# Reordering of the attention pipeline on the scalar, tensor and vector engines in the second cross-attention layer

A Trainium2 kernel in raw Bass, reviewed for correctness before it was run.

## The reference

~~~python
import numpy as np
import jax
import jax.numpy as jnp
def _softmax(x, axis=-1):
    return jax.nn.softmax(x, axis=axis)
def _gelu(x):
    return jax.nn.gelu(x, approximate=True)
def _silu(x):
    return jax.nn.silu(x)
def _sigmoid(x):
    return jax.nn.sigmoid(x)
def _layernorm(x, axis=-1, eps=1e-05):
    m = jnp.mean(x, axis=axis, keepdims=True)
    v = jnp.var(x, axis=axis, keepdims=True)
    return (x - m) / jnp.sqrt(v + eps)
def _scatter_add(tgt, idx, src, axis=0):
    return tgt.at[idx].add(src)
def _segment_sum(src, seg, n):
    return jax.ops.segment_sum(src, seg, n)
kernel_name = 'mk_flamingo_gated_d2_seqx_r8_961d6b'
def setup_inputs(seed: int=0):
    np.random.seed(seed)
    _w = jnp.asarray
    def _rec_inputs():
        import jax
        import jax.numpy as jnp
        _rk = jax.random.key(seed)
        x = -0.0003929 + 0.9999 * jax.random.normal(jax.random.fold_in(_rk, 1), (16, 128, 128), jnp.float32)
        _lenS = 128 - jax.random.randint(jax.random.fold_in(_rk, 7), (16,), 0, max(1, 128 // 4) + 1, jnp.int32)
        _lenS2 = 128 - jax.random.randint(jax.random.fold_in(_rk, 8), (16,), 0, max(1, 128 // 4) + 1, jnp.int32)
        _ctx_768P = jax.random.normal(jax.random.fold_in(_rk, 11), (16, 16, 96), jnp.float32)
        _ctx_768c = jax.random.dirichlet(jax.random.fold_in(_rk, 511), 0.3 * jnp.ones((16,), jnp.float32), (16, 128))
        _ctx_768t = jnp.einsum('bsk,bkd->bsd', _ctx_768c, _ctx_768P)
        _ctx_768t = _ctx_768t * jax.lax.rsqrt(jnp.mean(jnp.square(_ctx_768t)) + 1e-12) * 0.953939
        ctx_768 = -7.36909e-05 + 0.999899 * (_ctx_768t + 0.3 * jax.random.normal(jax.random.fold_in(_rk, 611), (16, 128, 96), jnp.float32))
        _validS = jnp.arange(128)[None, :] < _lenS[:, None]
        _validS2 = jnp.arange(128)[None, :] < _lenS2[:, None]
        _causal = jnp.tril(jnp.ones((128, 128), dtype=bool))
        mask_BxS2_bf1 = jnp.ones((16, 128), dtype=bool)
        _g = jax.random.normal(jax.random.fold_in(_rk, 9001), (2, 2), jnp.float32)
        _g = jnp.sign(_g) * jnp.maximum(jnp.abs(_g), 1.0) + (_g == 0) * 1.0
        g_xattn = _g[0]
        g_ffn = _g[1]
        return (x, ctx_768, mask_BxS2_bf1, g_xattn, g_ffn)
    x, ctx_768, mask_BxS2_bf1, g_xattn, g_ffn = _rec_inputs()
    def _L0_xattn_setup():
        import jax, jax.numpy as jnp
        import numpy as np
        EPS = 1e-08
        key = jax.random.key(seed)
        kv, kt, k1, k2, k3, k4 = jax.random.split(key, 6)
        B, S = (16, 128)
        VD, TD, H = (128, 96, 64)
        visual_features = jax.random.normal(kv, (B, S, VD), dtype=jnp.float32)
        text_features = jax.random.normal(kt, (B, S, TD), dtype=jnp.float32)
        Wv = jax.random.normal(k1, (H, VD), dtype=jnp.float32) * (1.0 / np.sqrt(VD))
        bv = jax.random.normal(k2, (H,), dtype=jnp.float32) * 0.01
        Wt = jax.random.normal(k3, (H, TD), dtype=jnp.float32) * (1.0 / np.sqrt(TD))
        bt = jax.random.normal(k4, (H,), dtype=jnp.float32) * 0.01
        return {'visual_features': visual_features, 'text_features': text_features, 'Wv': Wv, 'bv': bv, 'Wt': Wt, 'bt': bt}
    _L0_xattn_all = _L0_xattn_setup()
    _L0_xattn_in = {k: v for k, v in _L0_xattn_all.items() if k in ('Wv', 'bv', 'Wt', 'bt')}
    del _L0_xattn_all
    def _L0_ffn_setup():
        import jax, jax.numpy as jnp
        import numpy as np
        HIDDEN = 128
        INNER = 512
        def _weight_quant(w):
            scale = 1.0 / jnp.clip(jnp.mean(jnp.abs(w)), 1e-05)
            wq = jnp.clip(jnp.round(w * scale), -1.0, 1.0) / scale
            return w + jax.lax.stop_gradient(wq - w)
        def _act_quant(x):
            scale = 127.0 / jnp.clip(jnp.max(jnp.abs(x), axis=-1, keepdims=True), 1e-05)
            xq = jnp.clip(jnp.round(x * scale), -128.0, 127.0) / scale
            return x + jax.lax.stop_gradient(xq - x)
        def _bitlinear(x, w):
            return jnp.einsum('bsi,oi->bso', _act_quant(x), _weight_quant(w))
        key = jax.random.key(seed)
        k0, k1, k2, k3 = jax.random.split(key, 4)
        x = jax.random.normal(k0, (4, 256, HIDDEN), dtype=jnp.float32)
        w_gate = jax.random.normal(k1, (INNER, HIDDEN), dtype=jnp.float32) / np.sqrt(HIDDEN)
        w_up = jax.random.normal(k2, (INNER, HIDDEN), dtype=jnp.float32) / np.sqrt(HIDDEN)
        w_down = jax.random.normal(k3, (HIDDEN, INNER), dtype=jnp.float32) / np.sqrt(INNER)
        return {'x': x, 'w_gate': w_gate, 'w_up': w_up, 'w_down': w_down}
    _L0_ffn_all = _L0_ffn_setup()
    _L0_ffn_in = {k: v for k, v in _L0_ffn_all.items() if k in ('w_gate', 'w_up', 'w_down')}
    del _L0_ffn_all
    def _L1_xattn_setup():
        import jax, jax.numpy as jnp
        import numpy as np
        import math
        B, N, M = (4, 128, 128)
        DIM, CTX_DIM = (128, 96)
        HEADS, DIM_HEAD = (16, 64)
        INNER = HEADS * DIM_HEAD
        def layer_norm(t, g, eps=1e-05):
            mean = jnp.mean(t, axis=-1, keepdims=True)
            var = jnp.mean((t - mean) ** 2, axis=-1, keepdims=True)
            return (t - mean) * jax.lax.rsqrt(var + eps) * g
        key = jax.random.key(seed)
        ks = jax.random.split(key, 8)
        return {'x': jax.random.normal(ks[0], (B, N, DIM), jnp.float32), 'context': jax.random.normal(ks[1], (B, M, CTX_DIM), jnp.float32), 'mask': jnp.ones((B, M), dtype=bool), 'g_norm': jnp.ones((DIM,), jnp.float32), 'null_kv': jax.random.normal(ks[2], (2, DIM_HEAD), jnp.float32), 'Wq': jax.random.normal(ks[3], (DIM, INNER), jnp.float32) * DIM ** (-0.5), 'Wkv': jax.random.normal(ks[4], (CTX_DIM, 2 * INNER), jnp.float32) * CTX_DIM ** (-0.5), 'Wout': jax.random.normal(ks[5], (INNER, DIM), jnp.float32) * INNER ** (-0.5), 'g_out': jnp.ones((DIM,), jnp.float32)}
    _L1_xattn_all = _L1_xattn_setup()
    _L1_xattn_in = {k: v for k, v in _L1_xattn_all.items() if k in ('g_norm', 'null_kv', 'Wq', 'Wkv', 'Wout', 'g_out')}
    del _L1_xattn_all
    def _L1_ffn_setup():
        import jax, jax.numpy as jnp
        import numpy as np
        QMAX = 127.0
        def _ste_round(v):
            return v + jax.lax.stop_gradient(jnp.round(v) - v)
        def _act_fake_quant(x, clip_factor):
            scale = jax.nn.sigmoid(clip_factor) * jnp.max(jnp.abs(x)) / QMAX
            return jnp.clip(_ste_round(x / scale), -QMAX - 1.0, QMAX) * scale
        def _weight_fake_quant(w):
            scale = jnp.max(jnp.abs(w), axis=1, keepdims=True) / QMAX
            return jnp.clip(_ste_round(w / scale), -QMAX - 1.0, QMAX) * scale
        key = jax.random.key(seed)
        k1, k2, k3, k4 = jax.random.split(key, 4)
        B, S, H, I = (8, 1024, 128, 352)
        return {'x': jax.random.normal(k1, (B, S, H), dtype=jnp.float32), 'clip_x': jnp.full((1,), 4.0, dtype=jnp.float32), 'clip_down': jnp.full((1,), 4.0, dtype=jnp.float32), 'w_gate': jax.random.normal(k2, (I, H), dtype=jnp.float32) * 0.02, 'w_up': jax.random.normal(k3, (I, H), dtype=jnp.float32) * 0.02, 'w_down': jax.random.normal(k4, (H, I), dtype=jnp.float32) * 0.02}
    _L1_ffn_all = _L1_ffn_setup()
    _L1_ffn_in = {k: v for k, v in _L1_ffn_all.items() if k in ('clip_x', 'clip_down', 'w_gate', 'w_up', 'w_down')}
    del _L1_ffn_all
    return {'x': x, 'ctx_768': ctx_768, 'mask_BxS2_bf1': mask_BxS2_bf1, 'g_xattn': g_xattn, 'g_ffn': g_ffn, 'L0_xattn_Wv': _L0_xattn_in['Wv'], 'L0_xattn_bv': _L0_xattn_in['bv'], 'L0_xattn_Wt': _L0_xattn_in['Wt'], 'L0_xattn_bt': _L0_xattn_in['bt'], 'L0_ffn_w_gate': _L0_ffn_in['w_gate'], 'L0_ffn_w_up': _L0_ffn_in['w_up'], 'L0_ffn_w_down': _L0_ffn_in['w_down'], 'L1_xattn_g_norm': _L1_xattn_in['g_norm'], 'L1_xattn_null_kv': _L1_xattn_in['null_kv'], 'L1_xattn_Wq': _L1_xattn_in['Wq'], 'L1_xattn_Wkv': _L1_xattn_in['Wkv'], 'L1_xattn_Wout': _L1_xattn_in['Wout'], 'L1_xattn_g_out': _L1_xattn_in['g_out'], 'L1_ffn_clip_x': _L1_ffn_in['clip_x'], 'L1_ffn_clip_down': _L1_ffn_in['clip_down'], 'L1_ffn_w_gate': _L1_ffn_in['w_gate'], 'L1_ffn_w_up': _L1_ffn_in['w_up'], 'L1_ffn_w_down': _L1_ffn_in['w_down']}
def reference(x, ctx_768, mask_BxS2_bf1, g_xattn, g_ffn, L0_xattn_Wv, L0_xattn_bv, L0_xattn_Wt, L0_xattn_bt, L0_ffn_w_gate, L0_ffn_w_up, L0_ffn_w_down, L1_xattn_g_norm, L1_xattn_null_kv, L1_xattn_Wq, L1_xattn_Wkv, L1_xattn_Wout, L1_xattn_g_out, L1_ffn_clip_x, L1_ffn_clip_down, L1_ffn_w_gate, L1_ffn_w_up, L1_ffn_w_down):
    import jax
    import jax.numpy as jnp
    def _L0_xattn_ref(visual_features, text_features, Wv, bv, Wt, bt):
        import jax, jax.numpy as jnp
        import numpy as np
        EPS = 1e-08
        v = jnp.einsum('bsd,hd->bsh', visual_features, Wv) + bv
        t = jnp.einsum('bsd,hd->bsh', text_features, Wt) + bt
        dots = jnp.einsum('bih,bjh->bij', v, t)
        vn = jnp.linalg.norm(v, axis=-1)
        tn = jnp.linalg.norm(t, axis=-1)
        denom = jnp.maximum(vn[:, :, None] * tn[:, None, :], EPS)
        return dots / denom
    def _L0_ffn_ref(x, w_gate, w_up, w_down):
        import jax, jax.numpy as jnp
        import numpy as np
        HIDDEN = 128
        INNER = 512
        def _weight_quant(w):
            scale = 1.0 / jnp.clip(jnp.mean(jnp.abs(w)), 1e-05)
            wq = jnp.clip(jnp.round(w * scale), -1.0, 1.0) / scale
            return w + jax.lax.stop_gradient(wq - w)
        def _act_quant(x):
            scale = 127.0 / jnp.clip(jnp.max(jnp.abs(x), axis=-1, keepdims=True), 1e-05)
            xq = jnp.clip(jnp.round(x * scale), -128.0, 127.0) / scale
            return x + jax.lax.stop_gradient(xq - x)
        def _bitlinear(x, w):
            return jnp.einsum('bsi,oi->bso', _act_quant(x), _weight_quant(w))
        gate = jax.nn.silu(_bitlinear(x, w_gate))
        up = _bitlinear(x, w_up)
        return _bitlinear(gate * up, w_down)
    def _L1_xattn_ref(x, context, mask, g_norm, null_kv, Wq, Wkv, Wout, g_out):
        import jax, jax.numpy as jnp
        import numpy as np
        import math
        B, N, M = (4, 128, 128)
        DIM, CTX_DIM = (128, 96)
        HEADS, DIM_HEAD = (16, 64)
        INNER = HEADS * DIM_HEAD
        def layer_norm(t, g, eps=1e-05):
            mean = jnp.mean(t, axis=-1, keepdims=True)
            var = jnp.mean((t - mean) ** 2, axis=-1, keepdims=True)
            return (t - mean) * jax.lax.rsqrt(var + eps) * g
        b = x.shape[0]
        scale = DIM_HEAD ** (-0.5)
        sqrt_scale = math.sqrt(scale)
        x = layer_norm(x, g_norm)
        q = x @ Wq
        kv = context @ Wkv
        k, v = jnp.split(kv, 2, axis=-1)
        def to_heads(t):
            return t.reshape(b, t.shape[1], HEADS, DIM_HEAD).transpose(0, 2, 1, 3)
        q, k, v = (to_heads(q), to_heads(k), to_heads(v))
        nk = jnp.broadcast_to(null_kv[0], (b, HEADS, 1, DIM_HEAD))
        nv = jnp.broadcast_to(null_kv[1], (b, HEADS, 1, DIM_HEAD))
        k = jnp.concatenate([nk, k], axis=2)
        v = jnp.concatenate([nv, v], axis=2)
        q = q * sqrt_scale
        k = k * sqrt_scale
        sim = jnp.einsum('bhid,bhjd->bhij', q, k)
        max_neg = -jnp.finfo(sim.dtype).max
        full_mask = jnp.pad(mask, ((0, 0), (1, 0)), constant_values=True)
        sim = jnp.where(full_mask[:, None, None, :], sim, max_neg)
        attn = jax.nn.softmax(sim.astype(jnp.float32), axis=-1).astype(sim.dtype)
        out = jnp.einsum('bhij,bhjd->bhid', attn, v)
        out = out.transpose(0, 2, 1, 3).reshape(b, -1, INNER)
        out = out @ Wout
        return layer_norm(out, g_out)
    def _L1_ffn_ref(x, clip_x, clip_down, w_gate, w_up, w_down):
        import jax, jax.numpy as jnp
        import numpy as np
        QMAX = 127.0
        def _ste_round(v):
            return v + jax.lax.stop_gradient(jnp.round(v) - v)
        def _act_fake_quant(x, clip_factor):
            scale = jax.nn.sigmoid(clip_factor) * jnp.max(jnp.abs(x)) / QMAX
            return jnp.clip(_ste_round(x / scale), -QMAX - 1.0, QMAX) * scale
        def _weight_fake_quant(w):
            scale = jnp.max(jnp.abs(w), axis=1, keepdims=True) / QMAX
            return jnp.clip(_ste_round(w / scale), -QMAX - 1.0, QMAX) * scale
        xq = _act_fake_quant(x, clip_x[0])
        gate = jnp.einsum('bsh,ih->bsi', xq, _weight_fake_quant(w_gate))
        up = jnp.einsum('bsh,ih->bsi', xq, _weight_fake_quant(w_up))
        h = _act_fake_quant(jax.nn.silu(gate) * up, clip_down[0])
        return jnp.einsum('bsi,hi->bsh', h, _weight_fake_quant(w_down))
    x = x + jnp.tanh(g_xattn[0]) * _L0_xattn_ref(_layernorm(x, axis=-1), ctx_768, L0_xattn_Wv, L0_xattn_bv, L0_xattn_Wt, L0_xattn_bt)
    x = x + jnp.tanh(g_ffn[0]) * _L0_ffn_ref(_layernorm(x, axis=-1), L0_ffn_w_gate, L0_ffn_w_up, L0_ffn_w_down)
    x = x + jnp.tanh(g_xattn[1]) * _L1_xattn_ref(_layernorm(x, axis=-1), ctx_768, mask_BxS2_bf1, L1_xattn_g_norm, L1_xattn_null_kv, L1_xattn_Wq, L1_xattn_Wkv, L1_xattn_Wout, L1_xattn_g_out)
    x = x + jnp.tanh(g_ffn[1]) * _L1_ffn_ref(_layernorm(x, axis=-1), L1_ffn_clip_x, L1_ffn_clip_down, L1_ffn_w_gate, L1_ffn_w_up, L1_ffn_w_down)
    return x
_drawn_inputs = setup_inputs
def setup_inputs(seed=0):
    import zlib
    import numpy as np
    out = dict(_drawn_inputs(seed))
    spreads = {'g_ffn': (-1.0, 0.6), 'L1_xattn_g_norm': (1.0, 0.2), 'L1_xattn_g_out': (1.0, 0.2)}
    factors = {'L0_xattn_bv': 8.0,
     'L0_xattn_bt': 8.0,
     'L1_ffn_w_gate': 8.0,
     'L1_ffn_w_up': 8.0,
     'L1_ffn_w_down': 8.0}
    for name, (base, spread) in spreads.items():
        noise = np.random.default_rng([zlib.crc32(name.encode()), seed]).standard_normal(out[name].shape)
        drawn = base * np.exp(spread * noise) if base else spread * noise
        out[name] = jnp.asarray(drawn.astype(out[name].dtype))
    for name, factor in factors.items():
        out[name] = (out[name] * factor).astype(out[name].dtype)
    return out
~~~

## The kernel before

This version passed the check below.

Parts that the change does not touch are left out, as marked.

~~~python
from contextlib import ExitStack
import concourse.bass as bass
from concourse import mybir
ALU = mybir.AluOpType
ACT = mybir.ActivationFunctionType
AX_X = mybir.AxisListType.X
AX_XY = mybir.AxisListType.XY
F32 = mybir.dt.float32
F32R = mybir.dt.float32r
BF16 = mybir.dt.bfloat16
U8 = mybir.dt.uint8
MAGIC = 12582912.0
LN_EPS = 1e-5
COS_EPS = 1e-8
SCALE_FLOOR = 1e-5
QMAX = 127.0
class Signal:
    def __init__(self, sem, per=0, start=0):
        self.sem, self.per, self.start = sem, per, start
    def at(self, k, turn=0):
        return turn * self.per + (k + self.start)
def flamingo_kernel(nc, x, ctx_in, mask, g_xattn, g_ffn, wv0, bv0, wt0, bt0, wg0, wu0, wd0, g_norm, null_kv,
                    wq, wkv, wout, g_out, clip_x, clip_down, wg1, wu1, wd1, out):
    B, S, D = x.shape
    CD = ctx_in.shape[2]
    H0 = wv0.shape[0]
    I0 = wg0.shape[0]
    INNER = wq.shape[1]
    DH = null_kv.shape[1]
    NH = INNER // DH
    I1 = wg1.shape[0]
    P = 128
    assert S == P and D == P and 2 * DH == P
    G = 4
    NG = B // G
    T = G * S
    C0 = I0 // P
    NCH = INNER // P
    HPU = 4
    UPT = 2 * NH // HPU
    NPAIR = B // 2
    K1 = S + 1
    NS = UPT * NPAIR
# ... lines 44 to 46 left out
    SMALL_LOADS = 8
    W1_LOADS = 5
    SETUP_V = 17
    ATT_SCALE = float(DH) ** -0.5
    assert DH == 64
    es = ExitStack()
    with es:
        def sb(name, shape, dt=F32):
            return es.enter_context(nc.sbuf_tensor(name, shape, dt))
        def signal(name, per=0, start=None):
            if start is None:
                start = 1 if per else 0
            return Signal(es.enter_context(nc.semaphore(name)), per, start)
        psum = es.enter_context(nc.psum_tensor("psum", [P, 8, 512], F32))
        bank = [psum[:, n, :] for n in range(8)]
        gu_bank = [(bank[5], bank[6]), (bank[4], bank[2])]
        X = sb("X", [P, B, D])
        KT = sb("KT", [P, NCH, B * K1])
        KTb = KT[:, :, :].rearrange("p c (b t) -> p c b t", b=B)
        V = sb("V", [P, B, NH, DH])
# ... lines 67 to 100 left out
        with ExitStack() as early:
            wv_hi, wv_lo = (early.enter_context(nc.sbuf_tensor(n, [P, INNER], F32R))[:, :] for n in ("wv_hi", "wv_lo"))
# ... lines 103 to 113 left out
        FREE_EARLY = 7700 - NCH * 2 * S - 4 * 2 * S - 4
# ... lines 115 to 165 left out
        XN = KT[:, 0, 0:B * D].rearrange("p (b d) -> p b d", b=B)
# ... lines 167 to 247 left out
        NKV = NCH + 2 * G
        kv_done, kv_out = per_group("kv_done", NKV), per_group("kv_out", NKV)
        third_in, third_out = sig("third_in"), sig("third_out")
        THIRD = (("cm", 0), ("xn", 0), ("v", 0), ("cm", 1), ("xn", 1), ("v", 1), ("xn", 2), ("u", 0), ("v", 2),
# ... lines 252 to 282 left out
        RPP = UPT // 2
        NR = NS // 2
        NT = NR // 2
        Y_AT, Y_STATS_AT, Y_AGGR_AT, RSTD_Y_AT, X3_AT = 9, 10, 11, 11, 12
        X_STATS_AT, X_AGGR_AT, RSTD_X_AT, XN4_AT, GM_AT = 13, 14, 14, 15, 17
        SPLIT_AT = 4
# ... lines 289 to 291 left out
        def pair_at(m, at):
            t, k = divmod(m - at, RPP)
            return t if k == 0 and 0 <= t < NPAIR else None
        def q_round(r):
            return divmod(r, RPP) if RPP <= r < NR else None
        def q_count(t, hg):
            return RPP * t + hg + 1
        def in_rounds(r):
            return 0 <= r < NR
        def column(h, j):
            return (j % 2) * HPU + 2 * h + j // 2
# ... lines 303 to 361 left out
        def _(pool):
# ... lines 363 to 508 left out
            pool.wait_ge(setup_a.sem, setup_a.at(9))
            def pair_work(m):
                if 9 <= m < 21 and m % 2 == 1:
                    down_weights((m - 9) // 2)
# ... lines 513 to 524 left out
                if t is not None and t + 2 < NPAIR:
                    split_x(t + 2)
            for M in range(NT + 1):
                for k in range(2):
                    for n in range(4 * (M - 1) + 2 * k, 4 * (M - 1) + 2 * k + 2):
                        if 0 <= n < NS - 1:
                            normalise(n)
                    pair_work(2 * M + k)
            rstd_x(NPAIR - 3)
            rstd_y(NPAIR - 2)
# ... lines 535 to 538 left out
            for f in range(1, NG):
# ... lines 540 to 544 left out
                pool.tensor_scalar(uds[f % 2], uds[f % 2], MAGIC + QMAX, MAGIC - QMAX - 1.0, ALU.min,
                                   ALU.max).then_inc(d_up.sem, 1)
            for f in range(1, NG):
                pool.wait_ge(d_copy.sem, d_copy.at(f))
# ... lines 549 to 551 left out
        def _(act):
# ... lines 553 to 776 left out
            h_quantised(2, 0)
            kv_evac(43)
            h_quantised(2, 1)
            h_quantised(2, 2)
            kv_evac(44)
            u_evac(3)
            h_quantised(2, 3)
            kv_evac(45)
            x_evac(1)
            silu(3, 0)
            for k in range(46, 48):
                kv_evac(k)
            silu(3, 1)
            kv_evac(48)
            silu(3, 2)
            for k in range(49, 51):
                kv_evac(k)
            silu(3, 3)
            kv_evac(51)
            act.activation(table_out[:, :], tg[:, 0:1], ACT.Exp)
            for k in range(52, 54):
                kv_evac(k)
            x_evac(2)
            kv_evac(54)
            wq_high()
            kv_evac(55)
            h_quantised(3, 0)
            h_quantised(3, 1)
            kv_evac(56)
            h_quantised(3, 2)
            kv_evac(57)
            h_quantised(3, 3)
            for k in range(58, 64):
                kv_evac(k)
            q_evac(0, bank[0])
            q_evac(1, bank[1])
            x_evac(3)
            q_evac(2, bank[0])
            q_evac(3, bank[1])
            def o_evac(r):
                act.wait_ge(ot_done.sem, ot_done.at(2 * r + 2))
                if r >= 2:
                    act.wait_ge(wo_done.sem, wo_done.at(2 * r - 2))
                act.activation(oT[r % 2], bank[4 + r % 2], ACT.Identity, bias=nv_col[:, 0:1]).then_inc(ot_out.sem, 1)
            def y_evac(t):
                act.wait_ge(wo_done.sem, wo_done.at(UPT * (t + 1)))
                if t > 0:
                    act.wait_ge(x3_done.sem, x3_done.at(t))
                act.activation(yS.rearrange("p b d -> p (b d)"), bank[7][:, 0:2 * D], ACT.Copy).then_inc(y_out.sem, 1)
            def q_round_evac(t, hg):
                act.wait_ge(q_done.sem, q_done.at(q_count(t, hg)))
                act.wait_ge(sim_done.sem, sim_done.at(2 * (RPP * (t - 1) + hg) + 2))
                act.activation(qT[:, 2 * hg:2 * hg + 2, :], bank[6].rearrange("p (c t) -> p c t", c=2),
                               ACT.Copy).then_inc(q_out.sem, 1)
            def exponents(n):
                r, h = divmod(n, 2)
                act.wait_ge(max_done.sem, max_done.at(r + 1))
                if h == 0:
                    act.activation(null_exp[r % 2][:, :], nmx[r % 2][:, :], ACT.Exp)
                if n >= 5:
                    act.wait_ge(pt_done.sem, pt_done.at(n - 4))
                for j in range(HPU):
                    at, col = 2 * h + j // 2, column(h, j)
                    ins = act.activation(Sx[n % 5][:, j, :], bank[2 * (r % 2) + j % 2][:, at * S:(at + 1) * S], ACT.Exp,
                                         bias=nmx[r % 2][:, col:col + 1], accum_out=key_sum[r % 2][:, col:col + 1])
                ins.then_inc(exp_done.sem, 1)
            for M in range(NT + 1):
                for k in range(2):
                    n = 4 * (M - 1)
                    if n >= 0:
                        exponents(n + k)
                    if q_round(2 * M + k):
                        q_round_evac(*q_round(2 * M + k))
                if M >= 1:
                    exponents(n + 2)
                    exponents(n + 3)
                for r in (2 * M - 4, 2 * M - 3):
                    if in_rounds(r):
                        o_evac(r)
                t = pair_at(2 * M + 1, Y_AT)
                if t is not None and M < NT:
                    y_evac(t)
            act.wait_ge(pt_done.sem, pt_done.at(NS))
            act.wait_ge(ot_done.sem, ot_done.at(NS - 4))
            act.activation(PTs[(NS - 1) % 4], bank[2], ACT.Copy).then_inc(pt_last.sem, 1)
            y_evac(NPAIR - 2)
            o_evac(NR - 2)
            o_evac(NR - 1)
            def x_quantised(f):
                act.wait_ge(d_tr.sem, d_tr.at(f + 1))
                if f >= 2:
                    act.wait_ge(d_gu.sem, d_gu.at(NC1 * (f - 1)))
                act.activation(xq1[f % 2], bank[(0, 7)[f % 2]], ACT.Identity, bias=-MAGIC).then_inc(d_xq.sem, 1)
            act.activation(table_out[:, :], tg[:, 0:1], ACT.Silu)
            x_quantised(0)
            x_quantised(1)
            act.wait_ge(gmax_v.sem, gmax_v.at(5))
            for f in range(NG):
                for c in range(NC1):
                    n = NC1 * f + c
                    act.wait_ge(d_gu.sem, d_gu.at(n + 1))
                    if f == 2 or f > 2 and c < NC1 - 1:
                        act.wait_ge(d_h.sem, d_h.at(by_vector(f - 2, c)))
                    elif f > 2:
                        act.wait_ge(d_hp.sem, d_hp.at(f - 2))
                    act.activation(sg1[f % 2][:, c, :], bank[1 + 2 * c], ACT.Silu,
                                   scale=dq1[:, 0, c:c + 1]).then_inc(d_silu.sem, 1)
                    if c == 0 and 1 <= f < NG - 1:
                        x_quantised(f + 1)
                    if c == NC1 - 1 and f > 0:
                        act.activation(up_c[f % 2], bank[2 + 2 * c], ACT.Copy).then_inc(d_copy.sem, 1)
            act.wait_ge(gmax_v.sem, gmax_v.at(10))
            for g in range(NG):
                if g >= 2:
                    act.wait_ge(e_cl.sem, e_cl.at(2 * (g - 1)))
                w = T // 2 if g < 2 else T
                for at in range(0, T, w):
                    for c in range(NC1):
                        act.activation(uh[g % 2][:, c, at:at + w], Hh[:, c, g * T + at:g * T + at + w], ACT.Identity,
                                       bias=MAGIC, scale=sxu[:, c:c + 1]).then_inc(e_u.sem, 1)
        @block.tensor
        def _(pe):
            def transpose(dst, src):
                m = src.shape[0]
                return pe.transpose(dst, src, ident[0:m, 0:m])
            def product3(dst, a_hi, a_lo, b_hi, b_lo):
                pe.matmul(dst, a_hi, b_hi, start=True, stop=False)
                pe.matmul(dst, a_hi, b_lo, start=False, stop=False)
                return pe.matmul(dst, a_lo, b_hi, start=False, stop=True)
            def keep_clock(dst, n):
                for _ in range(n):
                    pe.matmul(dst[:, 0:P], ident[:, :], ident[:, :], start=True, stop=True)
            def keep_clock_long(dst, n):
                for _ in range(n):
                    pe.matmul(dst[:, 0:I1], wgT1[:, 0:P], wuT1[:, 0:I1], start=True, stop=True)
            pe.wait_ge(ident_ready.sem, ident_ready.at(1))
            keep_clock(bank[7], 9)
            pe.wait_ge(ld_l0.sem, ld_l0.at(32))
            pe.wait_ge(setup_v.sem, setup_v.at(2))
            transpose(bank[1][:, 0:B], mask_f).then_inc(setup_t.sem, 1)
            transpose(bank[3][:, 0:H0], wL0[0:H0, :])
            transpose(bank[3][0:CD, H0:2 * H0], wT0[0:H0, :]).then_inc(setup_t.sem, 1)
            def weight_sums():
                pe.wait_ge(setup_v.sem, setup_v.at(4))
                pe.matmul(bank[4][:, 4:4 + B], ones[:, :], not_mcol[:, :], start=True, stop=True)
                pe.matmul(bank[4][:, 0:3], ones[:, :], ms0[:, 0:3], start=True, stop=True).then_inc(setup_t.sem, 1)
            def ternary_transposes():
                pe.wait_ge(setup_v.sem, setup_v.at(8))
                for n in range(3):
                    for c in range(C0):
# ... lines 927 to 1076 left out
            def dots(s):
# ... lines 1078 to 1083 left out
                for c in range(2):
                    both = (bank[2].rearrange("p (h c t) -> p h c t", h=2, c=2)[:, :, c, :],
                            t_sb.rearrange("p (h c t) -> p h c t", h=2, c=2)[:, :, c, :])
                    ins = pe.matmul(both[0], v_sb[:, c * S:(c + 1) * S], both[1], start=True, stop=True)
                ins.then_inc(dots_done.sem, 1)
            def spread_norms(s):
# ... lines 1090 to 1284 left out
                    pe.wait_ge(exp_done.sem, exp_done.at(NS - 2 if n < NS - 1 else NS))
                elif r % 2 == 1:
                    pe.wait_ge(pt_out.sem, pt_out.at(n - 1))
                elif r >= 2:
                    pe.wait_ge(ot_out.sem, ot_out.at(r - 1 + h))
                for j in range(HPU):
                    ins = transpose(p_bank(n)[:, j * S:(j + 1) * S], Sx[n % 5][:, j, :])
                ins.then_inc(pt_done.sem, 1)
            def values(n):
                b, hg = unit(n)
                r, h = divmod(n, 2)
                if n < NS - 1:
                    pe.wait_ge(pt_out.sem, pt_out.at(n + 1))
                else:
                    pe.wait_ge(pt_last.sem, pt_last.at(1))
                if r >= NR - 2:
                    pe.wait_ge(ot_out.sem, ot_out.at(r - 1))
                elif r % 2 == 0:
                    pe.wait_ge(pt_out.sem, pt_out.at(2 * r + 3))
                else:
                    pe.wait_ge(pt_out.sem, pt_out.at(2 * r + 2))
                for j in range(HPU):
                    rows = slice(DH * (j % 2), DH * (j % 2) + DH)
                    at = h * 2 * S + (j // 2) * S
                    ins = pe.matmul(bank[4 + r % 2][rows, at:at + S], V[:, b, HPU * hg + j, :],
                                    PTs[n % 4][:, j * S:(j + 1) * S], start=True, stop=True)
                ins.then_inc(ot_done.sem, 1)
            def out_proj(m, h):
                t, hg = divmod(m, RPP)
                pe.wait_ge(ot_out.sem, ot_out.at(m + 1))
                if hg == 0:
                    if t == 0:
                        pe.wait_ge(ld_wo2.sem, ld_wo2.at(16))
                    elif t < NPAIR - 1:
                        pe.wait_ge(y_out.sem, y_out.at(t))
                    else:
                        pe.wait_ge(exp_done.sem, exp_done.at(NS))
                for j in range(2):
                    at = (2 * h + j) * S
                    ins = pe.matmul(bank[7 if t < NPAIR - 1 else 3][:, h * D:(h + 1) * D], oT[m % 2][:, at:at + S], wo[:, 2 * hg + j, :],
                                    start=(hg == 0 and h == 0 and j == 0), stop=(hg == RPP - 1 and j == 1),
                                    skip_group_check=True)
                ins.then_inc(wo_done.sem, 1)
            pe.wait_ge(third_out.sem, third_out.at(len(THIRD)))
            pe.wait_ge(x2_ready.sem, x2_ready.at(0, NG))
            pe.wait_ge(h_ready.sem, h_ready.at(0, NG))
            pe.wait_ge(hqT_ready.sem, hqT_ready.at(0, NG))
            def both(stage, r):
                if in_rounds(r):
                    for h in range(2):
                        stage(r, h)
            def round_transposes(r, h):
                p_transposes(2 * r + h)
            def round_values(r, h):
                values(2 * r + h)
            def round_scores(r, h):
                if r > 0:
                    scores(2 * r + h)
            def queries(r):
                if q_round(r):
                    t, hg = q_round(r)
                    pe.wait_ge(xs_ready.sem, xs_ready.at(t + 1))
                    pe.wait_ge(q_out.sem, q_out.at(q_count(t, hg) - 1))
                    for c in range(2):
                        ins = q_proj(t, 2 * hg + c, bank[6][:, c * 2 * S:(c + 1) * 2 * S])
                    ins.then_inc(q_done.sem, 1)
            for M in range(NT + 1):
                both(round_transposes, 2 * M - 4)
                queries(2 * M)
                both(out_proj, 2 * M - 6)
                both(round_transposes, 2 * M - 3)
                queries(2 * M + 1)
                both(out_proj, 2 * M - 5)
                if M == NT:
                    p_transposes(NS - 4)
                both(round_values, 2 * M - 4)
                both(round_values, 2 * M - 3)
                both(round_scores, 2 * M)
                both(round_scores, 2 * M + 1)
            p_transposes(NS - 3)
            p_transposes(NS - 2)
            both(out_proj, NR - 4)
            p_transposes(NS - 1)
            both(out_proj, NR - 3)
            both(round_values, NR - 2)
            both(round_values, NR - 1)
            both(out_proj, NR - 2)
            both(out_proj, NR - 1)
            def global_max(n):
                pe.wait_ge(gmax_v.sem, gmax_v.at(1 + 5 * n))
                pe.matmul(bank[7][:, 0:P], g1[:, n:n + 1].to_broadcast([P, P]), ident[:, :], start=True,
                          stop=True).then_inc(gmax_t.sem, 1)
            keep_clock_long(bank[6], 33)
            global_max(0)
            keep_clock_long(bank[6], 9)
            def x_transposes(f):
                if f > 0:
                    pe.wait_ge(d_up.sem, d_up.at(2 * f))
                if f >= 2:
                    pe.wait_ge(d_xq.sem, d_xq.at(f - 1))
                for b in range(G):
                    if f == 0 and b % 2 == 0:
                        pe.wait_ge(d_u.sem, d_u.at(3 + b // 2))
                    ins = transpose(bank[(0, 7)[f % 2]][:, b * S:(b + 1) * S], uds[f % 2][:, b, :])
                ins.then_inc(d_tr.sem, 1)
            x_transposes(0)
            for f in range(NG):
                if f + 1 < NG:
                    x_transposes(f + 1)
                pe.wait_ge(d_xq.sem, d_xq.at(f + 1))
                for c in range(NC1):
                    if f == 1 or f > 1 and c < NC1 - 1:
                        pe.wait_ge(d_h.sem, d_h.at(by_vector(f - 1, c)))
                    elif f > 1:
                        pe.wait_ge(d_copy.sem, d_copy.at(f - 1))
                    pe.matmul(bank[1 + 2 * c], wgT1[:, c * P:(c + 1) * P], xq1[f % 2], start=True, stop=True)
                    pe.matmul(bank[2 + 2 * c], wuT1[:, c * P:(c + 1) * P], xq1[f % 2], start=True,
                              stop=True).then_inc(d_gu.sem, 1)
            keep_clock_long(bank[0], 26)
            global_max(1)
            keep_clock_long(bank[0], 12)
            pe.wait_ge(wd_terms.sem, wd_terms.at(6))
            for g in range(NG):
                if g >= 2:
                    pe.wait_ge(e_hq.sem, e_hq.at(g + 3))
                for b in range(G):
                    if g < 2 and b % 2 == 0:
                        pe.wait_ge(e_hq.sem, e_hq.at(2 * g + b // 2 + 1))
                    for c, (a, m) in enumerate(CHUNKS1):
                        for k, w in enumerate((wdT1, wd_mid, wd_low)):
                            ins = pe.matmul(bank[g][:, b * D:(b + 1) * D], hq1[g % 2][0:m, c, b * S:(b + 1) * S],
                                            w[0:m, c, :], start=(c == 0 and k == 0), stop=(c == NC1 - 1 and k == 2))
                ins.then_inc(e_down.sem, 1)
        @block.vector
        def _(dve):
            for k in range(2):
                dve.memset(w1[k][96:P, 2 * P:3 * P], 1.0)
                dve.memset((wgT1, wuT1)[k][:, I1:I1P], 0.0)
            dve.memset(hgm[:, :], 0.0).then_inc(setup_v.sem, 1)
            for h in range(2):
                mine, other = slice(H0 * h, H0 * h + H0), slice(H0 * (1 - h), H0 * (1 - h) + H0)
                dve.memset(halves[mine, h, :], 1.0)
                dve.memset(halves[other, h, :], 0.0)
                dve.memset(t_sb[other, h * 2 * S:(h + 1) * 2 * S], 0.0).then_inc(halves_ready.sem, 1)
            dve.wait_ge(ld_mask.sem, ld_mask.at(16))
            dve.tensor_copy(mask_f, mask_u8).then_inc(setup_v.sem, 1)
# ... lines 1431 to 1443 left out
            def ternary_weights():
                dve.wait_ge(setup_t.sem, setup_t.at(3))
                dve.tensor_scalar(masked[:, :], bank[4][:, 4:4 + B], -1.0, 1.0, ALU.mult, ALU.add)
                dve.tensor_scalar(ms0[:, 3:6], bank[4][:, 0:3], 1.0 / (I0 * D), SCALE_FLOOR, ALU.mult,
                                  ALU.max).then_inc(setup_v.sem, 1)
                dve.wait_ge(setup_v.sem, setup_v.at(5))
                dve.reciprocal(ms0[:, 0:3], ms0[:, 3:6]).then_inc(setup_v.sem, 1)
# ... lines 1451 to 1455 left out
                for k in range(3):
                    ins = dve.tensor_scalar(w0[k], w0[k], -1.0, MAGIC, ALU.max, ALU.add)
                ins.then_inc(setup_v.sem, 1)
            def gated_mean():
# ... lines 1460 to 1467 left out
            def int8_weights():
                dve.wait_ge(ld_w1.sem, ld_w1.at(16 * W1_LOADS))
                for k in range(2):
                    dve.tensor_reduce(rs1[:, 0, 3 * k:3 * k + 3], w1[k].rearrange("p (c d) -> p c d", c=NC1), AX_X,
                                      ALU.max, apply_absolute_value=True)
                dve.tensor_reduce(rs1[:, 0, 6:7], w1[2], AX_X, ALU.max,
                                  apply_absolute_value=True).then_inc(setup_v.sem, 1)
                dve.wait_ge(setup_v.sem, setup_v.at(13))
# ... lines 1476 to 1542 left out
            def row_max(s):
                dve.wait_ge(xn_ready.sem, xn_ready.at(1, s))
                dve.tensor_reduce(am[:, :], xn, AX_X, ALU.max, apply_absolute_value=True).then_inc(quant_step.sem, 1)
            def row_scale(s):
                dve.wait_ge(quant_step.sem, quant_step.at(1, s))
                dve.tensor_scalar(dq[:, :], am[:, :], SCALE_FLOOR, 1.0 / QMAX, ALU.max,
                                  ALU.mult).then_inc(quant_step.sem, 1)
                dve.wait_ge(quant_step.sem, quant_step.at(2, s))
# ... lines 1551 to 1565 left out
            def h_max(f, b):
                dve.wait_ge(h_ready.sem, h_ready.at(b + 1, f))
                ins = dve.tensor_reduce(hm[:, b:b + 1], hbuf[:, b, :], AX_X, ALU.max, apply_absolute_value=True)
                if b == G - 1:
                    ins.then_inc(hmax_done.sem, 1)
            def h_scale(f):
                dve.wait_ge(hmax_done.sem, hmax_done.at(1, f))
                dve.tensor_tensor(hc[:, :], hm[:, :], dqu[:, :], ALU.mult).then_inc(hscale.sem, 1)
                dve.wait_ge(hscale.sem, hscale.at(1, f))
                dve.tensor_scalar(hc[:, :], hc[:, :], SCALE_FLOOR, 1.0 / QMAX, ALU.max,
                                  ALU.mult).then_inc(hscale.sem, 1)
                dve.wait_ge(hscale.sem, hscale.at(2, f))
# ... lines 1578 to 1728 left out
            third_norm(3)
            def p_evac(n):
                dve.wait_ge(pt_done.sem, pt_done.at(n + 1))
                if n >= 4:
                    dve.wait_ge(ot_done.sem, ot_done.at(n - 3))
                src = bank[4 + n % 2] if n < NS - 4 else bank[(6, 0, 1)[n - NS + 4]]
                dve.tensor_copy(PTs[n % 4], src).then_inc(pt_out.sem, 1)
            def maxima(r):
                dve.wait_ge(sim_done.sem, sim_done.at(2 * r + 2))
                sim = psum[:, 2 * (r % 2):2 * (r % 2) + 2, :].rearrange("p a (k t) -> p (a k) t", t=S)
                dve.tensor_reduce(rmx[r % 2][:, :], sim, AX_X, ALU.max, negate=True).then_inc(round_max.sem, 1)
                dve.wait_ge(round_max.sem, round_max.at(r + 1))
                dve.tensor_scalar(nmx[r % 2][:, :], rmx[r % 2][:, :], 0.0, None, ALU.min).then_inc(max_done.sem, 1)
# ... lines 1742 to 1762 left out
                    dve.wait_ge(y_norm.sem, y_norm.at(min(t, NPAIR - 2)))
                for bb in range(2):
                    dve.wait_ge(y_stats.sem, y_stats.at(2 * t + bb + 1))
                    dve.bn_aggr(mvy[:, bb, :], sty[:, bb, :]).then_inc(y_aggr.sem, 1)
            def last_normalise():
                n = NS - 1
                b, hg = unit(n)
                dve.wait_ge(rden_done.sem, rden_done.at(n + 1))
                dve.tensor_tensor(Sx[n % 5], Sx[n % 5], bcast(rden[n % 2][:, :], S), ALU.mult).then_inc(p_last.sem, 1)
            def output_row(t, bb):
                return bank[3][:, bb * D:(bb + 1) * D] if t == NPAIR - 1 else yS[:, bb, :]
            def last_statistics():
                dve.wait_ge(wo_done.sem, wo_done.at(NS))
                for bb in range(2):
                    dve.bn_stats(sty[:, bb, :], output_row(NPAIR - 1, bb)).then_inc(y_stats.sem, 1)
            def centred(t):
                dve.wait_ge(y_aggr.sem, y_aggr.at(2 * t + 2))
                dve.wait_ge(x3_done.sem, x3_done.at(t))
                for bb in range(2):
                    dve.scalar_tensor_tensor(out=yS[:, bb, :], in0=output_row(t, bb), scalar=mvy[:, bb, 0:1],
                                             in1=gout_bc[:, :], op0=ALU.subtract, op1=ALU.mult).then_inc(y_centred.sem, 1)
            def pair_output(t):
                dve.wait_ge(rstdy_done.sem, rstdy_done.at(t + 1))
                for bb in range(2):
                    dve.wait_ge(y_centred.sem, y_centred.at(2 * (t - NPAIR + 2) + bb + 1))
                    ins = dve.scalar_tensor_tensor(out=pair_row(t, bb), in0=yS[:, bb, :], scalar=rstdy[:, bb:bb + 1],
                                                   in1=pair_row(t, bb), op0=ALU.mult, op1=ALU.add)
                ins.then_inc(x3_done.sem, 1)
            def x_statistics(t):
                dve.wait_ge(x3_done.sem, x3_done.at(t + 1))
                for bb in range(2):
                    dve.bn_stats(stx[:, bb, :], pair_row(t, bb)).then_inc(x_stats.sem, 1)
            def x_aggregate(t):
                for bb in range(2):
                    dve.wait_ge(x_stats.sem, x_stats.at(2 * t + bb + 1))
                    dve.bn_aggr(mvx[:, bb, :], stx[:, bb, :]).then_inc(x_aggr.sem, 1)
            def next_norm(t, bb):
                dve.wait_ge(rstdx_done.sem, rstdx_done.at(t + 1))
                dve.wait_ge(x_aggr.sem, x_aggr.at(2 * (t + 1)))
                dve.tensor_scalar(XN[:, 2 * t + bb, :], pair_row(t, bb), mvx[:, bb, 0:1], rstdx[:, bb:bb + 1],
                                  ALU.subtract, ALU.mult).then_inc(xn4_done.sem, 1)
            def pair_max(t):
                dve.wait_ge(xn4_done.sem, xn4_done.at(2 * (t + 1)))
                dve.tensor_reduce(gm[:, t:t + 1], XN[:, 2 * t:2 * t + 2, :], AX_XY, ALU.max,
                                  apply_absolute_value=True).then_inc(gm_done.sem, 1)
            def pair_work(m):
                t = pair_at(m, Y_STATS_AT)
                if t is not None:
                    y_statistics(t)
                t = pair_at(m, Y_AGGR_AT)
                if t is not None:
                    y_aggregate(t)
                t = pair_at(m, X_STATS_AT)
                if t is not None:
                    x_statistics(t)
                t = pair_at(m, X_AGGR_AT)
                if t is not None:
                    x_aggregate(t)
                for bb in range(2):
                    t = pair_at(m, XN4_AT + bb)
                    if t is not None:
                        next_norm(t, bb)
                t = pair_at(m, GM_AT)
                if t is not None:
                    pair_max(t)
            for M in range(NT + 1):
                old, new = 4 * (M - 2), 4 * (M - 1)
                if old >= 0:
                    p_evac(old)
                    p_evac(old + 1)
                if new >= 0:
                    denominators(new)
                if old >= 0:
                    p_evac(old + 2)
                if new >= 0:
                    denominators(new + 1)
                if old >= 0:
                    p_evac(old + 3)
                if M == NT:
                    p_evac(NS - 4)
                pair_work(2 * M)
                if new >= 0:
                    denominators(new + 2)
                pair_work(2 * M + 1)
                if new >= 0:
                    denominators(new + 3)
                if M < NT:
                    maxima(2 * M)
                    maxima(2 * M + 1)
            last_normalise()
            p_evac(NS - 3)
            p_evac(NS - 2)
            x_aggregate(NPAIR - 3)
            y_statistics(NPAIR - 2)
            y_aggregate(NPAIR - 2)
            next_norm(NPAIR - 3, 0)
            next_norm(NPAIR - 3, 1)
            centred(NPAIR - 2)
            pair_max(NPAIR - 3)
            pair_output(NPAIR - 2)
            x_statistics(NPAIR - 2)
            x_aggregate(NPAIR - 2)
            last_statistics()
            y_aggregate(NPAIR - 1)
            next_norm(NPAIR - 2, 0)
            next_norm(NPAIR - 2, 1)
            centred(NPAIR - 1)
            pair_output(NPAIR - 1)
            x_statistics(NPAIR - 1)
            x_aggregate(NPAIR - 1)
            pair_max(NPAIR - 2)
            for bb in range(2):
                next_norm(NPAIR - 1, bb)
            pair_max(NPAIR - 1)
            def global_scale(n, src, col, clip):
                dve.tensor_reduce(g1[:, n:n + 1], src, AX_X, ALU.max).then_inc(gmax_v.sem, 1)
                dve.wait_ge(gmax_t.sem, gmax_t.at(1 + n))
                dve.tensor_reduce(gx[:, n:n + 1], bank[7][:, 0:P], AX_X, ALU.max).then_inc(gmax_v.sem, 1)
                dve.wait_ge(gmax_v.sem, gmax_v.at(2 + 5 * n))
                dve.tensor_scalar(sx[:, col:col + 1], gx[:, n:n + 1], tg[:, clip:clip + 1], 1.0 / QMAX, ALU.mult,
                                  ALU.mult).then_inc(gmax_v.sem, 1)
                dve.wait_ge(gmax_v.sem, gmax_v.at(3 + 5 * n))
                dve.reciprocal(sx[:, col + 1:col + 2], sx[:, col:col + 1]).then_inc(gmax_v.sem, 1)
                dve.wait_ge(gmax_v.sem, gmax_v.at(4 + 5 * n))
            dve.wait_ge(gm_done.sem, gm_done.at(NPAIR))
            global_scale(0, gm[:, :], 0, 4)
            for k in range(2):
                at = slice(k * G // 2, (k + 1) * G // 2)
                dve.tensor_scalar(uds[0][:, at, :], XN[:, at, :], sx[:, 1:2], MAGIC, ALU.mult,
                                  ALU.add).then_inc(d_u.sem, 1)
            for k in range(2):
                at = slice(k * G // 2, (k + 1) * G // 2)
                dve.wait_ge(d_u.sem, d_u.at(k + 1))
                dve.tensor_scalar(uds[0][:, at, :], uds[0][:, at, :], MAGIC + QMAX, MAGIC - QMAX - 1.0, ALU.min,
                                  ALU.max).then_inc(d_u.sem, 1)
            for k in range(2):
                ins = dve.tensor_scalar(dq1[:, k, :], rs1[:, 0, 3 * k:3 * k + 3], sx[:, 0:1], None, ALU.mult)
            ins.then_inc(gmax_v.sem, 1)
            def h_columns(f, c0, c1):
                return Hh[:, c0:c1, f * T:(f + 1) * T]
            def maxima_of(f):
                if f > 0:
                    dve.wait_ge(d_h.sem, d_h.at(by_vector(f, NC1 - 2)))
                    dve.wait_ge(d_hp.sem, d_hp.at(f))
                else:
                    dve.wait_ge(d_h.sem, d_h.at(by_vector(f, NC1 - 1)))
                dve.tensor_reduce(hgm[:, NC1 * f:NC1 * (f + 1)], h_columns(f, 0, NC1), AX_X, ALU.max,
                                  apply_absolute_value=True).then_inc(d_hmax.sem, 1)
            for f in range(NG):
                for c in range(NC1 if f == 0 else NC1 - 1):
                    dve.wait_ge(d_silu.sem, d_silu.at(NC1 * f + c + 1))
                    dve.tensor_tensor(h_columns(f, c, c + 1), psum[:, 2 + 2 * c:3 + 2 * c, :], sg1[f % 2][:, c:c + 1, :],
                                      ALU.mult).then_inc(d_h.sem, 1)
                if f > 0:
                    maxima_of(f - 1)
# ... lines 1918 to 1926 left out
            def h_quantised(g):
                parts = 2 if g < 2 else 1
                w = T // parts
                for k in range(parts):
# ... lines 1931 to 1937 left out
                    dve.wait_ge(e_cl.sem, e_cl.at(n))
                    dve.tensor_scalar(h, h, -QMAX - 1.0, None, ALU.max).then_inc(e_hq.sem, 1)
            def scaled_out(g, parts=1):
                dve.wait_ge(e_down.sem, e_down.at(g + 1))
# ... lines 1942 to 1954 left out
_INS = ['x', 'ctx_768', 'mask_BxS2_bf1', 'g_xattn', 'g_ffn', 'L0_xattn_Wv', 'L0_xattn_bv', 'L0_xattn_Wt', 'L0_xattn_bt',
# ... lines 1956 to 1958 left out
def kernel(**inputs):
# ... lines 1960 to 1964 left out
    for name in _INS:
# ... lines 1966 to 1969 left out
        args.append(nc.dram_tensor(f"in_{name}", a.shape, mybir.dt.from_np(a.dtype), kind="ExternalInput").ap())
    shape = inputs['x'].shape
    args.append(nc.dram_tensor("out_x", shape, F32, kind="ExternalOutput").ap())
# ... lines 1973 to 1976 left out
~~~

## The change

The edit reschedules the software pipeline over 64 attention units so that the engines wait less on one another. The scalar engine evacuates the attention outputs of older rounds one trip later, between the first and second exponentials of a trip, and spreads the query evacuations between the remaining exponentials. The tensor engine issues queries first and scores ahead of the value products. The vector engine interleaves denominators, transposed-probability copies and row maxima so that maxima are ready sooner.

~~~diff
--- before.py
+++ after.py
@@ -840,23 +840,30 @@
                     ins = act.activation(Sx[n % 5][:, j, :], bank[2 * (r % 2) + j % 2][:, at * S:(at + 1) * S], ACT.Exp,
                                          bias=nmx[r % 2][:, col:col + 1], accum_out=key_sum[r % 2][:, col:col + 1])
                 ins.then_inc(exp_done.sem, 1)
             for M in range(NT + 1):
-                for k in range(2):
-                    n = 4 * (M - 1)
-                    if n >= 0:
-                        exponents(n + k)
-                    if q_round(2 * M + k):
-                        q_round_evac(*q_round(2 * M + k))
-                if M >= 1:
+                n = 4 * (M - 1)
+                if n >= 0:
+                    exponents(n)
+                if M < NT:
+                    for r in (2 * M - 6, 2 * M - 5):
+                        if in_rounds(r):
+                            o_evac(r)
+                if n >= 0:
+                    exponents(n + 1)
+                if q_round(2 * M):
+                    q_round_evac(*q_round(2 * M))
+                if n >= 0:
                     exponents(n + 2)
+                if q_round(2 * M + 1):
+                    q_round_evac(*q_round(2 * M + 1))
+                if n >= 0:
                     exponents(n + 3)
-                for r in (2 * M - 4, 2 * M - 3):
-                    if in_rounds(r):
-                        o_evac(r)
                 t = pair_at(2 * M + 1, Y_AT)
                 if t is not None and M < NT:
                     y_evac(t)
+            for r in range(NR - 6, NR - 2):
+                o_evac(r)
             act.wait_ge(pt_done.sem, pt_done.at(NS))
             act.wait_ge(ot_done.sem, ot_done.at(NS - 4))
             act.activation(PTs[(NS - 1) % 4], bank[2], ACT.Copy).then_inc(pt_last.sem, 1)
             y_evac(NPAIR - 2)
@@ -1348,20 +1355,20 @@
                     for c in range(2):
                         ins = q_proj(t, 2 * hg + c, bank[6][:, c * 2 * S:(c + 1) * 2 * S])
                     ins.then_inc(q_done.sem, 1)
             for M in range(NT + 1):
+                queries(2 * M)
                 both(round_transposes, 2 * M - 4)
-                queries(2 * M)
                 both(out_proj, 2 * M - 6)
                 both(round_transposes, 2 * M - 3)
                 queries(2 * M + 1)
                 both(out_proj, 2 * M - 5)
                 if M == NT:
                     p_transposes(NS - 4)
+                both(round_scores, 2 * M)
+                both(round_scores, 2 * M + 1)
                 both(round_values, 2 * M - 4)
                 both(round_values, 2 * M - 3)
-                both(round_scores, 2 * M)
-                both(round_scores, 2 * M + 1)
             p_transposes(NS - 3)
             p_transposes(NS - 2)
             both(out_proj, NR - 4)
             p_transposes(NS - 1)
@@ -1826,29 +1833,28 @@
                 if t is not None:
                     pair_max(t)
             for M in range(NT + 1):
                 old, new = 4 * (M - 2), 4 * (M - 1)
-                if old >= 0:
-                    p_evac(old)
-                    p_evac(old + 1)
                 if new >= 0:
                     denominators(new)
-                if old >= 0:
-                    p_evac(old + 2)
+                for n in range(max(old, 0), old + 2):
+                    p_evac(n)
                 if new >= 0:
                     denominators(new + 1)
-                if old >= 0:
-                    p_evac(old + 3)
+                for n in range(max(old, 0), old + 4):
+                    if n >= old + 2:
+                        p_evac(n)
                 if M == NT:
                     p_evac(NS - 4)
-                pair_work(2 * M)
                 if new >= 0:
                     denominators(new + 2)
+                pair_work(2 * M)
                 pair_work(2 * M + 1)
+                if M < NT:
+                    maxima(2 * M)
                 if new >= 0:
                     denominators(new + 3)
                 if M < NT:
-                    maxima(2 * M)
                     maxima(2 * M + 1)
             last_normalise()
             p_evac(NS - 3)
             p_evac(NS - 2)
~~~

## The check

The check is the build for the chip, then a run in the instruction-level simulator with its race detector on. The run must end, and the outputs must be finite and agree with the reference within bounds. The ways it can end:

A. it passes
B. a data race: two accesses to the same memory (SBUF, PSUM or DRAM) that nothing orders, a PSUM bank conflict among them
C. a semaphore race: a wait that different increments can meet, or an increment or clear that is not ordered with a wait and can change what the wait sees
D. deadlock or hang: instructions wait on each other for ever, whether the build finds the cycle, the simulator stops, or the run times out
E. NaN or inf turns up in an output or on the way
F. wrong values: finite, but they differ from the reference by more than the check allows
G. a read of memory that was never written or still holds another tile's data, or an access out of bounds
H. the build refuses the kernel: no space, an operand or instruction that the hardware rules do not allow, or a check of the builder such as low-precision accumulation
I. the chip stops the program with an error

## The review, before the run

Sizes: NS = 64 units, NR = 32 rounds, RPP = 4, NT = 16, so M runs 0..16. Trip M covers exponents 4M-4..4M-1, transposes and values of rounds 2M-4 and 2M-3, and scores of rounds 2M and 2M+1.

**Banks 4 and 5 (transposes, then values).** `p_transposes` on an even round waits `ot_out.at(r - 1 + h)`. Trip M's round 2M-4 therefore needs `o_evac(2M-6)` for h = 0 and `o_evac(2M-5)` for h = 1. The old code issued these at the end of trip M-1. The new code issues them in trip M, between `exponents(n)` and `exponents(n + 1)`.

`Sx` has five slots, so `exponents(n)` waits `pt_done.at(n - 4)`. `exponents(4M-3)` then needs unit 4M-8 transposed, and that needs `o_evac(2M-6)`. In trips M < 16 the evacuation is issued just before, so the chain closes. Its own waits, `ot_done.at(2r+2)` and `wo_done.at(2r-2)`, are met by PE trip M-1.

**Last trip, M = 16.** The evacuation is guarded by `if M < NT`, and rounds 26..29 move to `for r in range(NR - 6, NR - 2)` after the loop.
- After trip 15, `o_evac` has run for rounds 0..25, so `ot_out` is 26.
- The scalar engine issues `exponents(60)`, which needs `pt_done` 56; PE trip 15 supplies it.
- It then reaches `exponents(61)`, which waits `pt_done.at(57)`: unit 56 must be transposed out of `Sx[1]`.
- On PE, unit 56 is round 28, h = 0, and waits `ot_out.at(27)`, which is `o_evac(26)`.
- `o_evac(26)` sits behind `exponents(61)`..`exponents(63)` in the same scalar stream. The PSUM page of the Trainium skill describes that engine's queue as strict FIFO, so it cannot be overtaken.

Each side waits for the other. The left-out first branch of `p_transposes` offers no escape for unit 56. The branch that waits `exp_done.at(NS - 2)` = 62 offers none either: that also needs `exponents(61)`. The old order had `o_evac(26)` and `o_evac(27)` at the end of trip 15, before this point. This is the least trustworthy place.

**Closed suspicions in earlier trips.**
- `key_sum` and `null_exp` have two copies. `maxima(2M)` now precedes `denominators(new + 3)`, but that unit belongs to round 2M-1. The copy released by `maxima(2M)` was read by `new` and `new + 1`, both earlier. `maxima(2M + 1)` still follows `new + 3`.
- `PTs[n % 4]`: `p_evac` waits `ot_done.at(n - 3)`, supplied by PE trip M-1 even with values moved last.
- Values into banks 4 and 5 still wait `pt_out.at(2 * r + 3)` or `pt_out.at(2 * r + 2)`, so the copied transposes are out first.
- Bank 6: queries wait `q_out` for the previous round, and each evacuation waits `q_done`. `qT` reuse waits `sim_done` of round r-4.
- Scores before values: trip M's transposes come first, so the exponentials that free banks 0..3 can finish. The waits inside `scores` are not shown. A missing one there is the main way a race could come first.
- `oT[r % 2]` waits `wo_done`; `y_evac(t)` follows `o_evac(2M-5)` in its trip, so all eight projections can complete.
- DVE `range(max(old, 0), old + 2)` and `range(max(old, 0), old + 4)` are empty for M = 0 and 1. From M = 2 they issue each unit once.
- `pair_work` keeps its internal order. In the Pool's first half-trip the normalisations, which come first, need only `new` and `new + 1`, so moving `pair_work(2M)` behind `denominators(new + 2)` makes no cycle.
- Every `o_evac` round is still issued exactly once; the fault is position, not count.
- No shapes, dtypes, allocations or arithmetic change, so values, NaN and build rules are not at issue.

Chances: A 3%, B 4%, C 1%, D 89%, E 0.5%, F 1%, G 0.5%, H 0.5%, I 0.5%.

Forecast: D

## The result

The version deadlocked.

~~~text
DeadlockException: Deadlock detected!
simulate(): machine quiescent with 29 timeline(s) still parked — deadlock:
  core 0 I-1485: parked on DeviceAcquire { device: Engine { engine: Activation, component: WAIT_STAGE }, role: OTHER, parts: DeviceParts { mask: 65535, mode: 0 } }
  core 0 I-1485: parked on SemWait { wait: SyncWait { sync_type: semaphore, id: 175, ant_name: Some("pt_done"), wait_mode: sem_ge_imm, wait_value: Some(57), wait_reg: None }, receive_overhead_ns: 8 }
  core 0 I-1486: parked on DeviceAcquire { device: Engine { engine: Activation, component: WAIT_STAGE }, role: OTHER, parts: DeviceParts { mask: 65535, mode: 0 } }
  core 0 I-1487: parked on DeviceAcquire { device: Engine { engine: Activation, component: WAIT_STAGE }, role: OTHER, parts: DeviceParts { mask: 65535, mode: 0 } }
  core 0 I-1488: parked on DeviceAcquire { device: Engine { engine: Activation, component: WAIT_STAGE }, role: OTHER, parts: DeviceParts { mask: 65535, mode: 0 } }
  core 0 I-1490: parked on DeviceAcquire { device: Engine { engine: Activation, component: WAIT_STAGE }, role: OTHER, parts: DeviceParts { mask: 65535, mode: 0 } }
  core 0 I-1492: parked on DeviceAcquire { device: Engine { engine: Activation, component: WAIT_STAGE }, role: OTHER, parts: DeviceParts { mask: 65535, mode: 0 } }
  core 0 I-1493: parked on DeviceAcquire { device: Engine { engine: Activation, component: ISSUE_QUEUE }, role: OTHER, parts: DeviceParts { mask: 65535, mode: 0 } }
  core 0 I-1493: parked on DeviceAcquire { device: Engine { engine: Activation, component: WAIT_STAGE }, role: OTHER, parts: DeviceParts { mask: 65535, mode: 0 } }
  core 0 I-3841: parked on DeviceAcquire { device: Engine { engine: PE, component: WAIT_STAGE }, role: OTHER, parts: DeviceParts { mask: 65535, mode: 0 } }
  core 0 I-3841: parked on SemWait { wait: SyncWait { sync_type: semaphore, id: 178, ant_name: Some("ot_out"), wait_mode: sem_ge_imm, wait_value: Some(27), wait_reg: None }, receive_overhead_ns: 29 }
  core 0 I-3842: parked on DeviceAcquire { device: Engine { engine: PE, component: WAIT_STAGE }, role: OTHER, parts: DeviceParts { mask: 65535, mode: 0 } }
  core 0 I-3843: parked on DeviceAcquire { device: Engine { engine: PE, component: WAIT_STAGE }, role: OTHER, parts: DeviceParts { mask: 65535, mode: 0 } }
  core 0 I-3844: parked on DeviceAcquire { device: Engine { engine: PE, component: WAIT_STAGE }, role: OTHER, parts: DeviceParts { mask: 65535, mode: 0 } }
  core 0 I-3846: parked on DeviceAcquire { device: Engine { engine: PE, component: WAIT_STAGE }, role: OTHER, parts: DeviceParts { mask: 65535, mode: 0 } }
[cut]
~~~

## The repair

A later version passed the same check. Against the failing version:

~~~diff
--- before.py
+++ after.py
@@ -838,36 +838,35 @@
                 for j in range(HPU):
                     at, col = 2 * h + j // 2, column(h, j)
                     ins = act.activation(Sx[n % 5][:, j, :], bank[2 * (r % 2) + j % 2][:, at * S:(at + 1) * S], ACT.Exp,
                                          bias=nmx[r % 2][:, col:col + 1], accum_out=key_sum[r % 2][:, col:col + 1])
                 ins.then_inc(exp_done.sem, 1)
             for M in range(NT + 1):
                 n = 4 * (M - 1)
                 if n >= 0:
                     exponents(n)
-                if M < NT:
-                    for r in (2 * M - 6, 2 * M - 5):
-                        if in_rounds(r):
-                            o_evac(r)
+                for r in (2 * M - 6, 2 * M - 5):
+                    if in_rounds(r):
+                        o_evac(r)
                 if n >= 0:
                     exponents(n + 1)
                 if q_round(2 * M):
                     q_round_evac(*q_round(2 * M))
                 if n >= 0:
                     exponents(n + 2)
                 if q_round(2 * M + 1):
                     q_round_evac(*q_round(2 * M + 1))
                 if n >= 0:
                     exponents(n + 3)
                 t = pair_at(2 * M + 1, Y_AT)
                 if t is not None and M < NT:
                     y_evac(t)
-            for r in range(NR - 6, NR - 2):
+            for r in range(NR - 4, NR - 2):
                 o_evac(r)
             act.wait_ge(pt_done.sem, pt_done.at(NS))
             act.wait_ge(ot_done.sem, ot_done.at(NS - 4))
             act.activation(PTs[(NS - 1) % 4], bank[2], ACT.Copy).then_inc(pt_last.sem, 1)
             y_evac(NPAIR - 2)
             o_evac(NR - 2)
             o_evac(NR - 1)
             def x_quantised(f):
                 act.wait_ge(d_tr.sem, d_tr.at(f + 1))
~~~

## Which parts matter

Each of these was run through the same check:

- only the part of the repair at lines 847 to 850 (from `if M < NT:`) of the failing version: failed with a data race ("PsumBankConflict: PSUM bank conflict (core 0): Activation READ(psum) and the earlier DVE READ(psum) both use PSUM bank 4, partitions 0-31, and nothing orders them: the earlier instruction is DVE instruction #636 and engine Activation is only synchronized with DVE instructions through #632. Two engines may not access one 2048-byte PSUM bank within the same 32-partition quadrant at the same time, reads included and whether or not their bytes overlap (here partitions 0-127 on DVE and 0-127 on Activation): the bank is one single-ported RAM per partition and ")
- only the part of the repair at lines 864 to 864 (from `for r in range(NR - 6, NR - 2):`) of the failing version: deadlocked, as before

## Why

**Lines at fault.** In the scalar stream, the new loop body guards the evacuations with `if M < NT:`. It leaves rounds 26 to 29 to `for r in range(NR - 6, NR - 2):` after the loop. With NR = 32 and NT = 16, trip 16 is the last trip of that loop.

**Code order, scalar engine.**
- In trips up to 15, `for r in (2 * M - 6, 2 * M - 5):` issues `o_evac` for rounds 0 to 25, so `ot_out` reaches 26.
- Trip 16 has n = 60. It issues `exponents(60)`, skips the evacuations, and reaches `exponents(61)`.
- `act.wait_ge(pt_done.sem, pt_done.at(n - 4))` then asks for 57. The message shows the scalar engine parked on `pt_done` with wait value 57.
- `o_evac(26)` stands later in the same stream, behind `exponents(61)`, `exponents(62)` and `exponents(63)`.

**Code order, tensor engine.**
- By the end of trip 15 the tensor engine has transposed units 0 to 55, so `pt_done` is 56.
- In trip 16, `queries(32)` does nothing. The next call is `both(round_transposes, 2 * M - 4)`, which starts with unit 56 (round 28, h = 0).
- `pe.wait_ge(ot_out.sem, ot_out.at(r - 1 + h))` asks for 27, the value in the second parked wait.

The scalar engine at `exponents(61)` waits for the transposes of unit 56. The tensor engine at unit 56 waits for `o_evac(26)`, which is behind `exponents(61)`. Neither can move. The old loop issued `o_evac(26)` and `o_evac(27)` at the end of trip 15, ahead of `exponents(61)`.

**The repair.** It has two parts, and the runs show that both are needed.
- Dropping `if M < NT:` (lines 847 to 850) makes trip 16 issue `o_evac(26)` and `o_evac(27)` between `exponents(60)` and `exponents(61)`. This breaks the cycle.
- Changing the tail to `range(NR - 4, NR - 2)` (line 864) makes it cover only rounds 28 and 29, so each round is evacuated once.

**Guard alone.** The code then issues the evacuations of rounds 26 and 27 twice, and the run ended in a bank conflict on PSUM bank 4 between an Activation read and a DVE read. The extra `o_evac(26)` reads `bank[4 + r % 2]`, which is bank 4. Its waits on `ot_done` 54 and `wo_done` 50 were met long before, so they order nothing against `p_evac(58)`, which also reads bank 4. Matching the message to that pair is inference; the DVE instruction numbers were not counted out. The second pass would also push `ot_out` ahead of its rounds.

**Tail alone.** The code then has no evacuation of rounds 26 and 27 at all. The scalar engine still parks at `exponents(61)`, before the tail, with `ot_out` at 26. The run deadlocked as before.

Together the two lines cure the fault: each round is evacuated once, and ahead of the wait that needs it.

**No part in it.** The reordering of queries, scores and values on the tensor engine, and of denominators, `p_evac`, `pair_work` and `maxima` on the vector engine, stays in the passing version unchanged.

**Not settled.** The evidence does not show whether the new order is faster. The alternative of restoring the old order for trip 15 only was not run.

## On a chip

Yes, the kernel would hang on a chip too, since the two semaphore waits cannot be satisfied whatever the timing; no chip run is shown. This rests on the code and on the PSUM page of the Trainium skill, which says that the scalar engine's queue is strict FIFO and that matmuls start and complete in program order, so neither stream can reach past its wait.

## The review in hindsight

The review was right, in both the letter and the mechanism. The deciding step was to work trip 16 separately instead of stopping at the general trip: "After trip 15, `o_evac` has run for rounds 0..25, so `ot_out` is 26." It then put the numbers 57 and 27 on the two waits, and both appear in the tool's message.

It also checked two branches of `p_transposes` and showed that neither frees the tensor engine. The message confirms that the `ot_out` branch was the one taken.

Its remark that "the fault is position, not count" agrees with the part runs. Moving the evacuations without trimming the tail breaks the count and gives a race instead. The earlier-trip suspicions it closed are borne out as well, because the tensor and vector reorderings pass unchanged after the repair.

## What to carry to other kernels

When a step is moved one trip later in a software pipeline, work the last trip with real numbers. A guard or a tail loop there can put a producer behind the wait that needs it in the same in-order stream. When a step moves from the tail into the loop, change the tail's range with it. Here the loop change alone issued two rounds twice and raced, and the tail change alone left two rounds out and still deadlocked.
